# A change to a kernel

A Trainium2 kernel in raw Bass. Each change is traced through the code before it is run; then its result is given, and at the end why.

## The inputs

From the reference program:

~~~python
kernel_name = 'mk_seq_postln_d2_jaxref_r8_15b184'
~~~

The reference program's inputs, by name, type and shape:

~~~text
L0_attn_x: float32 [4, 1024, 128]
L0_attn_Wqkv: float32 [384, 128]
L0_attn_Wout: float32 [128, 128]
L0_ffn_Wg: float32 [8, 128]
L0_ffn_W1: float32 [8, 256, 128]
L0_ffn_W2: float32 [8, 256, 128]
L0_ffn_W3: float32 [8, 128, 256]
L1_attn_w_qkv: float32 [384, 128]
L1_attn_w_out: float32 [128, 128]
L1_attn_b_out: float32 [128]
L1_ffn_rW1: float32 [128, 256]
L1_ffn_rb1: float32 [256]
L1_ffn_rW2: float32 [256, 4]
L1_ffn_rb2: float32 [4]
L1_ffn_We1: float32 [4, 128, 512]
L1_ffn_be1: float32 [4, 512]
L1_ffn_We2: float32 [4, 512, 128]
L1_ffn_be2: float32 [4, 128]
~~~

## The kernel

This version passes the check below. Parts that the changes do not touch are left out, as marked.

~~~python
from contextlib import ExitStack
import numpy as np
import concourse.bass as bass
from concourse import mybir
ALU = mybir.AluOpType
ACT = mybir.ActivationFunctionType
AXX = mybir.AxisListType.X
F32 = mybir.dt.float32
F32R = mybir.dt.float32r
U32 = mybir.dt.uint32
P = 128
B, T, D, H = 4, 1024, 128, 16
DK = D // H
NTOK = B * T
CH = 512
TPC = CH // P
CPB = T // CH
KT = T // P
NT = NTOK // P
HG = 4
G = H // HG
NG = B * G
SLOT = 32
E0, F0 = 8, 256
E1, F1 = 4, 512
NH = E0 * F0 // P
# ... lines 27 to 30 left out
NS = 2
NP = 4
AHEAD = 3
VW = P + SLOT
# ... lines 35 to 38 left out
        for kt in range(KT if not causal else (qc + 1) * TPC):
# ... lines 40 to 44 left out
class Layer:
    def __init__(self, n, sem):
        self.n = n
# ... lines 48 to 67 stand in the diff
        self.v_staged = sem(f"l{n}_v_staged")
        self.scores_ready = sem(f"l{n}_scores_ready")
        self.exp_done = sem(f"l{n}_exp_done")
        self.act_hi = sem(f"l{n}_act_hi")
        self.dve_hi = sem(f"l{n}_dve_hi")
        self.dve_lo = sem(f"l{n}_dve_lo")
        self.pool_lo = sem(f"l{n}_pool_lo")
# ... lines 75 to 78 left out
        self.spare_free = sem(f"l{n}_spare_free")
        self.chain = sem(f"l{n}_chain")
        self.normed = sem(f"l{n}_normed")
# ... lines 82 to 100 stand in the diff
        if s < 0:
            return (i - 1, s + self.S) if prev else None
        if s >= self.S:
            return (i + 1, s - self.S) if nxt else None
        return i, s
class Chain:
    def __init__(self, eng, sem):
        self.eng, self.sem, self.base, self.n = eng, sem, 0, 0
    def at(self, base):
        self.base, self.n = base, 0
    def link(self, ins, apart=None):
        self.n += 1
        ins.then_inc(self.sem, 1)
        self.eng.wait_ge(self.sem, self.base + self.n)
        if apart is not None:
            self.eng.sem_inc(apart, 1)
def build_program(nc, d, out):
    with ExitStack() as ctx:
        def sb(name, shape, dt=F32):
            return ctx.enter_context(nc.sbuf_tensor(name, shape, dt))
        def sem(name):
            return ctx.enter_context(nc.semaphore(name))
        bank = [ctx.enter_context(nc.psum_tensor(f"bank{i}", [P, CH], F32)) for i in range(4)]
        score = [ctx.enter_context(nc.psum_tensor(f"score{i}", [P, 2, CH], F32)) for i in range(NS)]
        hbank = [score[0][:, 0, :], score[0][:, 1, :], score[1][:, 0, :], score[1][:, 1, :]]
        ident = sb("ident", [P, P])
        tri = sb("tri", [P, P])
        expert_row = sb("expert_row", [2 * E0, E0, P], F32R)
        iota8 = sb("iota8", [P, E0])
        w_qkv0 = sb("w_qkv0", [P, 3, P])
        w_qkv1 = sb("w_qkv1", [P, 5, P])
        w_o = [sb(f"w_o{n}", [P, D]) for n in range(2)]
        b_o1 = sb("b_o1", [P, D])
# ... lines 134 to 138 left out
        rb2 = sb("rb2", [P, E1])
        be1 = sb("be1", [P, NH])
        be2 = sb("be2", [2 * E0, D])
        x_tm = sb("x_tm", [P, NT, D])
        v_all = sb("v_all", [P, NT, D])
# ... lines 144 to 158 left out
        with ExitStack() as overlay:
            def osb(name, shape, dt=F32):
                return overlay.enter_context(nc.sbuf_tensor(name, shape, dt))
            k_st = [osb(f"k_st{p}", [P, HG, T], F32R) for p in range(2)]
            q_st = [osb(f"q_st{p}", [P, T], F32R) for p in range(2)]
            v_st = osb("v_st", v_st_shape, F32R)
            probs = [osb(f"probs{p}", [P, 2, CH]) for p in range(NP)]
            p_hi = [osb(f"p_hi{p}", [P, 2, CH], F32R) for p in range(NP)]
            p_lo = [osb(f"p_lo{p}", [P, 2, CH], F32R) for p in range(NP)]
            o_sb = osb("o_sb", [P, CH])
            o_lo = osb("o_lo", [P, TPC, HG, DK])
            o_sum = osb("o_sum", [P, TPC, HG, DK])
            o_rcp = osb("o_rcp", [P, TPC, HG])
            negmax_h = osb("negmax_h", [P, KT, HG, 2])
# ... lines 173 to 178 stand in the diff
            xt = [osb(f"xt{i}", [P, CH]) for i in range(2)]
            xt2 = xt[1]
            x_hi = [osb(f"x_hi{i}", [P, CH], F32R) for i in range(2)]
# ... lines 182 to 207 stand in the diff
        we2_loaded = sem("we2_loaded")
        rows_ready = sem("rows_ready")
        w_upper = sem("w_upper")
        w_lower = sem("w_lower")
# ... lines 212 to 220 stand in the diff
                self.x_turned = sem(f"st{n}_x_turned")
                self.xt_ready = sem(f"st{n}_xt_ready")
                self.qkv_ready = sem(f"st{n}_qkv_ready")
                self.halves_hi = sem(f"st{n}_halves_hi")
                self.halves_lo = sem(f"st{n}_halves_lo")
                self.v_saved = sem(f"st{n}_v_saved")
# ... lines 227 to 233 stand in the diff
                self.o_turned = sem(f"st{n}_o_turned")
                self.ot_ready = sem(f"st{n}_ot_ready")
# ... lines 236 to 269 left out
                    self.xt2_ready = sem("st1_xt2_ready")
                else:
# ... lines 272 to 283 stand in the diff
            return i // G, i % G
        def o_bank(L, qc):
            return bank[qc] if L.causal else bank[0]
        def pe_max_job(pe, L, i, p, m):
            qt, j, half = m // (HG * 2), m // 2 % HG, m % 2
            pe.wait_ge(L.smax_free, i * L.max_jobs + m + 1)
            nc.tensor.matmul(bank[1 + m % 2][:, :], q_st[p][:, qt * P:(qt + 1) * P],
# ... lines 291 to 298 stand in the diff
                                           negmax2[:, half * TPC + t, :], ident[:, :])
            last.then_inc(L.spare_ready, 1)
        def pe_norm(pe, L, chunk, job):
            pe.wait_ge(L.o_saved, chunk + 1)
            pe.wait_ge(L.spare_free, job + 1)
            for t in range(TPC):
                last = nc.tensor.transpose(bank[3][:, t * P:(t + 1) * P], o_sb[:, t * P:(t + 1) * P], ident[:, :])
            last.then_inc(L.spare_ready, 1)
        def pe_scores(pe, L, i, p, s):
            qc, kt, hp, q0, w, _ = L.steps[s]
            pe.wait_ge(L.exp_done, i * L.S + s + 1)
            for a in range(2):
                j = 2 * hp + a
# ... lines 312 to 370 stand in the diff
            with pe.Fori(0, NG // 2 - 1) as u:
# ... lines 372 to 378 stand in the diff
            act.wait_ge(L.pv_done, i * L.S + s + 1)
            nc.scalar.activation(probs[s % NP][:, :, 0:w], score[s % NS][:, :, 0:w], ACT.Exp,
                                 scale=SCALE).then_inc(L.exp_done, 1)
        def wait_probs(eng, L, i, s):
            if L.causal:
                eng.wait_ge(L.clip_done, i * L.S + s + 1)
            else:
                eng.wait_ge(L.exp_done, NS + i * L.S + s + 1)
        def act_hi(act, L, i, s):
            if L.hi_on[s] != "act":
                return
            w = L.steps[s][4]
# ... lines 391 to 402 stand in the diff
                    act_exp(act, L, *ahead)
# ... lines 404 to 418 stand in the diff
                    act_hi(act, L, 0, s)
            act_round(act, L, 0, 0, False, True)
            with act.Fori(0, NG // 2 - 1) as u:
# ... lines 422 to 425 left out
        def dve_clip(dve, L, i, s):
            qc, kt, hp, q0, w, _ = L.steps[s]
# ... lines 428 to 431 left out
            if q0 == kt * P:
                dve_chain[0].link(ins)
                ins = nc.vector.tensor_tensor(e[:, :, 0:P], e[:, :, 0:P],
# ... lines 435 to 450 left out
        def dve_norm(dve, L, job, tile, g):
            c = dve_chain[0]
            turned = bank[3][:, :].rearrange("p (t j c) -> p t j c", t=TPC, j=HG)
            dve.wait_ge(L.spare_ready, job + 1)
            nc.vector.reciprocal(o_rcp[:, :, :], turned[:, :, :, DK])
            c.link(nc.vector.tensor_copy(o_lo[:, :, :, :], turned[:, :, :, LO:LO + DK]))
            c.link(nc.vector.tensor_tensor(o_sum[:, :, :, :], turned[:, :, :, 0:DK], o_lo[:, :, :, :], ALU.add))
            dve.sem_inc(L.spare_free, 1)
            dst = o_tm[:, bass.ds(tile, TPC), bass.ds(g * HG * DK, HG * DK)].rearrange("p t (j c) -> p t j c", c=DK)
            nc.vector.tensor_tensor(dst, o_sum[:, :, :, :],
                                    o_rcp[:, :, :, None].broadcast_to([P, TPC, HG, DK]),
                                    ALU.mult).then_inc(L.normed, 1)
        def dve_max_job(dve, L, i, m):
            qt, j, half = m // (HG * 2), m // 2 % HG, m % 2
# ... lines 465 to 486 stand in the diff
                    nc.vector.tensor_copy(o_sb[:, :], o_bank(L, qc)[:, :]).then_inc(L.o_saved, 1)
                    dve.wait_ge(L.o_saved, CPB * i + qc + 1)
                    dve.sem_inc(L.o_free, 1)
                ahead = L.around(i, s + AHEAD, prev, nxt)
                if ahead:
# ... lines 492 to 516 stand in the diff
                dve_hi(dve, L, 0, s)
                if s < AHEAD - 1:
                    lower_half(dve, nc.vector, L, 0, s, "dve", L.dve_lo)
            dve_round(dve, L, 0, False, True)
            total = c.n
            per = links(L, True, True)
            with dve.Fori(0, NG // 2 - 1) as u:
                for k in range(2):
                    c.at(total + (2 * u + k) * per)
                    dve_round(dve, L, 2 * u + 1 + k, True, True)
                    assert c.n == per
# ... lines 528 to 534 stand in the diff
                "p t (j c) -> p (t j) c", c=DK)
            dst = v_st[:, kt, :].rearrange("p (j c) -> p j c", c=VW)
            nc.gpsimd.tensor_copy(dst[:, :, 0:DK], src).then_inc(v_upper, 1)
            pool.wait_ge(v_upper, L.n * NG * KT + KT * i + kt + 1)
            pool.sem_inc(apart_pool, 1)
            nc.gpsimd.tensor_tensor(dst[:, :, LO:LO + DK], src, dst[:, :, 0:DK].bitcast(F32),
                                    ALU.subtract).then_inc(L.v_staged, 1)
        def pool_round(pool, L, i, prev, nxt):
            for s in range(L.S):
                ahead = L.around(i, s + AHEAD - 1, prev, nxt)
                if ahead:
                    lower_half(pool, nc.gpsimd, L, *ahead, "pool", L.pool_lo)
                if nxt:
                    for kt in range(KT):
                        if L.v_used[kt] == s - 1 or (s == L.S - 1 and L.v_used[kt] == s):
# ... lines 550 to 555 stand in the diff
            pool.wait_ge(fills, FILLS + 2 * L.n + 1)
            nc.gpsimd.memset(v_st[:, :, :].bitcast(F32).rearrange("p t (j c) -> p t j c", c=VW)[:, :, :, DK:DK + 1],
                             1.0).then_inc(fills, 1)
            pool.wait_ge(fills, FILLS + 2 * L.n + 2)
# ... lines 560 to 567 left out
            pool_round(pool, L, NG - 1, True, False)
# ... lines 569 to 622 stand in the diff
        for pl, steps in ((plan[0], (1, 2, 3, 4, 5, 6, 7, 8, 10, 11, None, 12, 13, 14)),
# ... lines 624 to 626 left out
        SPC = NH
        n_exp = [E0, E1]
        def wait_used(eng, signal, count):
# ... lines 630 to 633 left out
        def pe_hidden(pe, st, c, par, n, layer):
# ... lines 635 to 639 left out
            for k in range(2 if layer == 0 else 1):
                for a, (w, x) in enumerate(((w_hi[k], x_hi[par]), (w_lo[k], x_hi[par]), (w_hi[k], x_lo[par]))):
                    last = nc.tensor.matmul(hbank[2 * k + n % 2], w[:, slice_of(n)], x[:, :], start=(a == 0),
# ... lines 643 to 1003 left out
        def pool_end(pool, st, layer):
# ... lines 1005 to 1011 left out
            for c in (2 * B - 2, 2 * B - 1):
                pc.at(2 + 2 * (2 * B - 2) + c - (2 * B - 2))
# ... lines 1014 to 1043 stand in the diff
                sp.dma_start(w_raw[k][:, :], d[name]).then_inc(raw_loaded[k], 16)
            sp.dma_start(rope_a[:, :], d["rope_a"]).then_inc(w_loaded, 16)
            sp.dma_start(rope_b[:, :], d["rope_b"]).then_inc(w_loaded, 16)
            st = stages[1]
            with sp.Fori(0, B) as b:
# ... lines 1049 to 1055 stand in the diff
            sp_attention(sp, layers[1])
            sp.wait_ge(layers[1].normed, CPB * NG)
            sp.dma_start(w_raw[0][:, :], d["we1"]).then_inc(raw_loaded[0], 16)
            sp.dma_start(we2[:, :, :], d["we2"]).then_inc(we2_loaded, 16)
            st = stages[2]
            with sp.Fori(0, 2 * B) as c:
                sp.wait_ge(st.norm2, c + 1)
                sp.dma_start(out_tiles[:, bass.ds(c * TPC, TPC), :], x_out[:, :, :]).then_inc(st.stored, 16)
                sp.wait_ge(st.stored, 16 * (c + 1))
# ... lines 1065 to 1074 stand in the diff
            pool_attention(pool, layers[1])
# ... lines 1076 to 1091 stand in the diff
            act.wait_ge(stages[1].done, 2 * B + 1)
            act_attention(act, layers[1])
            act_end(act, stages[2], 1)
        @block.vector
        def _(dve):
            for L in layers:
                dve.sem_inc(L.exp_done, NS)
                dve.sem_inc(L.pv_done, NP)
                dve.sem_inc(L.o_free, 2 if L.causal else 1)
                dve.sem_inc(L.spare_free, 1)
            dve.sem_inc(layers[1].smax_free, NS)
            for st in stages[1:]:
                dve.sem_inc(st.s_done, NS)
                dve.sem_inc(st.gbc_saved, 1)
# ... lines 1106 to 1127 stand in the diff
            dve_end(dve, stages[1], 0)
            dve.wait_ge(stages[1].done, 2 * B + 1)
            dve_attention(dve, layers[1])
            dve.wait_ge(layers[1].normed, CPB * NG)
# ... lines 1132 to 1147 stand in the diff
            pe.wait_ge(stages[1].done, 2 * B + 1)
            pe_attention(pe, layers[1])
            pe_end(pe, stages[2], 1)
_IN_NAMES = ["x", "ident", "tri", "expert_row", "iota8", "w_qkv0", "w_qkv1", "w_o0", "w_o1", "rope_a",
             "rope_b", "b_o1", "wg", "w1", "w2", "w3", "rw1", "rb1", "rw2", "rb2", "we1", "be1", "we2", "be2"]
def _layout(i):
# ... lines 1154 to 1162 left out
    o["iota8"] = np.tile(np.arange(E0, dtype=f), (P, 1))
# ... lines 1164 to 1172 left out
    o["rope_a"] = c(np.tile(np.concatenate([cos, sin]), (H, 1)))
    o["rope_b"] = c(np.tile(np.concatenate([-sin, cos]), (H, 1)))
# ... lines 1175 to 1201 left out
~~~

## The check

Each version is built for the chip and then run in the instruction-level simulator with its race detector on. The run must end, and the outputs must be finite and agree with the reference within bounds. A version can fail by a data race, a semaphore race, a deadlock, NaN or inf, wrong values, a read of memory that it has not written, or a refusal by the build. The simulator fills memory that was never written with NaN and refuses most reads of bytes that still belong to an earlier tile.

## Change 1, to the kernel above

~~~diff
--- before.py
+++ after.py
@@ -48,20 +48,24 @@
         self.causal = n == 0
         self.steps = steps_of(self.causal)
         self.S = len(self.steps)
+        self.loads = 4 * HG if self.causal else 2 * HG + 2
         assert self.S % NP == 0 and self.S % NS == 0
         self.last = [s for s, x in enumerate(self.steps) if x[5]]
         if self.causal:
-            self.hi_on = ["act"] * self.S
+            self.hi_on = ["dve" if s % 6 == 2 else "act" for s in range(self.S)]
             self.lo_on = ["pool" if s % 2 else "dve" for s in range(self.S)]
         else:
-            self.hi_on = ["dve" if s > 25 and s % 2 else "act" for s in range(self.S)]
-            self.lo_on = ["pool" if s <= 25 and s % 4 else "dve" for s in range(self.S)]
+            self.hi_on = ["act"] * self.S
+            self.lo_on = ["pool" if s % 4 else "dve" for s in range(self.S)]
+        self.whole = [s for s in range(self.S) if s % 4 == 0] if self.causal else []
+        for s in self.whole:
+            self.hi_on[s] = self.lo_on[s] = None
         self.norm_prev, self.norm_0 = 2, self.last[0] + 3
-        self.max_from = 1
-        self.turn = [] if self.causal else [24, 25]
-        self.jobs0 = 1 + len(self.turn)
-        self.jobs = 2 + len(self.turn)
         self.max_jobs = 0 if self.causal else KT * HG * 2
+        self.max_step = 10
+        self.turn_here = None if self.causal else 11
+        self.turn_next = None if self.causal else 27
+        self.jobs = 2 if self.causal else 4
         self.v_used = [max(s for s, x in enumerate(self.steps) if x[1] == kt) for kt in range(KT)]
         self.stacks_loaded = [sem(f"l{n}_stacks_loaded{p}") for p in range(2)]
         self.zeroed = sem(f"l{n}_zeroed")
@@ -82,19 +86,25 @@
         if self.causal:
             self.clip_done = sem(f"l{n}_clip_done")
         else:
-            self.aug_loaded = [sem(f"l{n}_aug_loaded{p}") for p in range(2)]
+            self.aug_loaded = [[sem(f"l{n}_aug_loaded{p}{h}") for h in range(CPB)] for p in range(2)]
             self.smax_ready = sem(f"l{n}_smax_ready")
             self.smax_free = sem(f"l{n}_smax_free")
             self.negmax_ready = sem(f"l{n}_negmax_ready")
-    def spare_base(self, i):
-        return self.jobs0 + len(self.turn) + self.jobs * (i - 1)
-    def max_jobs_at(self, s):
-        if self.causal or s < self.max_from:
-            return range(0)
-        k = s - self.max_from
-        per = self.turn[0] - self.max_from
-        return range(min(self.max_jobs * k // per, self.max_jobs),
-                     min(self.max_jobs * (k + 1) // per, self.max_jobs))
+    def job_norm_prev(self, i):
+        return self.jobs * i - (1 if self.causal else 0)
+    def job_turn_here(self, i):
+        return self.jobs * i + 1
+    def job_norm_0(self, i):
+        return self.jobs * i + (0 if self.causal else 2)
+    def job_turn_next(self, i):
+        return self.jobs * i + 3
+    def max_jobs_at(self, s, nxt):
+        if self.causal:
+            return []
+        first = 2 * (s - self.max_step)
+        if first < 0:
+            return [(0, first + k + 2 * self.S) for k in range(2)]
+        return [(1, first + k) for k in range(2)] if nxt else []
     def count(self, on, who, i, s):
         return i * on.count(who) + on[:s + 1].count(who)
     def around(self, i, s, prev, nxt):
@@ -173,6 +183,8 @@
             negmax = osb("negmax", [P, KT, HG])
             negmax2 = osb("negmax2", [P, KT, 2 * HG])
             negmax_t = osb("negmax_t", [2 * HG, T], F32R)
+            ones_t = osb("ones_t", [HG, T])
+            zeros_t = osb("zeros_t", [HG, T])
         with ExitStack() as overlay:
             xs = [osb(f"xs{i}", [P, TPC, D]) for i in range(2)]
             x_out = osb("x_out", [P, TPC, D])
@@ -182,26 +194,28 @@
             x_lo = [osb(f"x_lo{i}", [P, CH], F32R) for i in range(2)]
             os_ = osb("os_", [P, TPC, D])
             ot = osb("ot", [P, CH])
-            rope_a = osb("rope_a", [P, T])
-            rope_b = osb("rope_b", [P, T])
             gate_bc = [osb(f"gate_bc{i}", [P, CH]) for i in range(2)]
             act_s = [osb(f"act_s{i}", [P, CH]) for i in range(2)]
             lin_u = [osb(f"lin_u{i}", [P, CH]) for i in range(2)]
             hid = [osb(f"hid{i}", [P, CH]) for i in range(2)]
             y_sb = osb("y_sb", [P, CH])
             res = [osb(f"res{i}", [P, TPC, D]) for i in range(2)]
-            rot = [osb(f"rot{i}", [P, CH]) for i in range(4)]
-            qk_hi = [osb(f"qk_hi{i}", [P, CH]) for i in range(2)]
-            qk_lo = [osb(f"qk_lo{i}", [P, CH]) for i in range(2)]
-            rh = osb("rh", [P, 2, CH])
+            qk_hi = [osb(f"qk_hi{i}", [P, CH]) for i in range(4)]
+            qk_lo = [osb(f"qk_lo{i}", [P, CH]) for i in range(4)]
             expert_raw = osb("expert_raw", [2 * E0, E0, P])
             gate_t = osb("gate_t", [2 * E0, CH], F32R)
             w_raw = [osb(f"w_raw{k}", [P, NH * P]) for k in range(2)]
             w_hi = [osb(f"w_hi{k}", [P, NH * P], F32R) for k in range(2)]
             w_lo = [osb(f"w_lo{k}", [P, NH * P], F32R) for k in range(2)]
-            we2 = osb("we2", [P, NH, P])
-        q_scr = [nc.dram_tensor(f"q_scr{n}", [B, 4, P, T], F32, kind="Internal").ap() for n in range(2)]
-        k_scr = [nc.dram_tensor(f"k_scr{n}", [B, 4, P, T], F32, kind="Internal").ap() for n in range(2)]
+            with ExitStack() as layer_only:
+                rope_a = layer_only.enter_context(nc.sbuf_tensor("rope_a", [P, T], F32))
+                rope_b = layer_only.enter_context(nc.sbuf_tensor("rope_b", [P, T], F32))
+                rot = [layer_only.enter_context(nc.sbuf_tensor(f"rot{i}", [P, CH], F32)) for i in range(4)]
+            with ExitStack() as layer_only:
+                rh = layer_only.enter_context(nc.sbuf_tensor("rh", [P, 2, CH], F32))
+                we2 = layer_only.enter_context(nc.sbuf_tensor("we2", [P, NH, P], F32))
+        q_scr = [nc.dram_tensor(f"q_scr{n}", [B, 2 + n, P, T], F32, kind="Internal").ap() for n in range(2)]
+        k_scr = [nc.dram_tensor(f"k_scr{n}", [B, 2 + n, P, T], F32, kind="Internal").ap() for n in range(2)]
         const_loaded = sem("const_loaded")
         w_loaded = sem("w_loaded")
         raw_loaded = [sem(f"raw_loaded{k}") for k in range(2)]
@@ -212,9 +226,10 @@
         fills = sem("fills")
         apart = sem("apart")
         v_upper = sem("v_upper")
-        FILLS = 3
+        FILLS = 1
         apart_pool = sem("apart_pool")
-        ones_stored = sem("ones_stored")
+        first_loaded = sem("first_loaded")
+        ones_loaded = sem("ones_loaded")
         layers = [Layer(n, sem) for n in range(2)]
         class Stage:
             def __init__(self, n):
@@ -227,7 +242,8 @@
                 self.stored = sem(f"st{n}_stored")
                 self.done = sem(f"st{n}_done")
                 if n == 0:
-                    self.x_in = sem("st0_x_in")
+                    self.x_in = [sem(f"st0_x_in{p}") for p in range(2)]
+                    self.pair_stored = [sem(f"st0_pair_stored{p}") for p in range(2)]
                     return
                 self.norm = sem(f"st{n}_norm")
                 self.o_in = sem(f"st{n}_o_in")
@@ -272,12 +288,12 @@
                     self.rh_ready = sem("st2_rh_ready")
         stages = [Stage(n) for n in range(3)]
         block = ctx.enter_context(nc.Block())
-        CONSTS = [(ident, "ident"), (tri, "tri"),
-                  (iota8, "iota8"), (w_qkv0, "w_qkv0"), (w_o[0], "w_o0"), (w_o[1], "w_o1")]
+        FIRST = [(ident, "ident"), (w_qkv0, "w_qkv0")]
+        CONSTS = [(tri, "tri"), (iota8, "iota8"), (w_o[0], "w_o0"), (w_o[1], "w_o1"), (expert_raw, "expert_row")]
         WEIGHTS = [(w_qkv1, "w_qkv1"), (wg, "wg"), (w3, "w3"), (rw1, "rw1"), (rb1, "rb1"), (rw2, "rw2"),
                    (be1, "be1"), (be2, "be2")]
-        ALL_CONSTS = 16 * (len(CONSTS) + 2)
-        ALL_W = 16 * (len(WEIGHTS) + 4)
+        ALL_CONSTS = 16 * len(CONSTS)
+        ALL_W = 16 * (len(WEIGHTS) + 5)
         x_tiles = d["x"].rearrange("(t p) c -> p t c", p=P)
         out_tiles = out.rearrange("(t p) c -> p t c", p=P)
         def bg(i):
@@ -291,8 +307,7 @@
                              k_st[p][:, j, half * CH:(half + 1) * CH],
                              start=True, stop=True).then_inc(L.smax_ready, 1)
         def pe_turn(pe, L, i, half, job):
-            if half == 0:
-                pe.wait_ge(L.negmax_ready, i + 1)
+            pe.wait_ge(L.negmax_ready, CPB * i + half + 1)
             pe.wait_ge(L.spare_free, job + 1)
             for t in range(TPC):
                 last = nc.tensor.transpose(bank[3][0:2 * HG, t * P:(t + 1) * P],
@@ -312,59 +327,65 @@
                 last = nc.tensor.matmul(score[s % NS][:, a, 0:w], k_st[p][:, j, kt * P:(kt + 1) * P],
                                         q_st[p][:, q0:q0 + w], start=True, stop=True)
             last.then_inc(L.scores_ready, 1)
-        def pe_loaded(pe, L, i, p):
-            if L.causal:
-                pe.wait_ge(L.stacks_loaded[p], 16 * 2 * HG * (i // 2 + 1))
-            else:
-                pe.wait_ge(L.aug_loaded[p], 16 * 2 * (i // 2 + 1))
+        def pe_loaded(pe, L, i, p, s):
+            if L.causal and s == 0:
+                pe.wait_ge(L.stacks_loaded[p], 16 * L.loads * (i // 2 + 1))
+            if not L.causal and s in (0, L.S // CPB):
+                pe.wait_ge(L.aug_loaded[p][s // (L.S // CPB)], 16 * 2 * (i // 2 + 1))
         def pe_values(pe, L, i, s):
             qc, kt, hp, q0, w, last_step = L.steps[s]
-            if L.hi_on[s] == "act":
-                pe.wait_ge(L.act_hi, L.count(L.hi_on, "act", i, s))
-            lo = L.dve_lo if L.lo_on[s] == "dve" else L.pool_lo
-            pe.wait_ge(lo, L.count(L.lo_on, L.lo_on[s], i, s))
+            if s in L.whole:
+                wait_probs(pe, L, i, s)
+            else:
+                if L.hi_on[s] == "act":
+                    pe.wait_ge(L.act_hi, L.count(L.hi_on, "act", i, s))
+                lo = L.dve_lo if L.lo_on[s] == "dve" else L.pool_lo
+                pe.wait_ge(lo, L.count(L.lo_on, L.lo_on[s], i, s))
             if hp == 0 and L.steps.index([x for x in L.steps if x[1] == kt][0]) == s:
                 pe.wait_ge(L.v_staged, KT * i + kt + 1)
             if kt == 0 and hp == 0:
                 pe.wait_ge(L.o_free, CPB * i + qc + 1)
             for a in range(2):
                 j = 2 * hp + a
-                for k, half in enumerate((p_hi, p_lo)):
+                v = v_st[:, kt, j * P:(j + 1) * P]
+                parts = [(v.bitcast(F32), probs)] if s in L.whole else [(v, p_hi), (v, p_lo)]
+                for k, (v, part) in enumerate(parts):
                     last = nc.tensor.matmul(o_bank(L, qc)[:, q0 - qc * CH:q0 - qc * CH + w],
-                                            v_st[:, kt, j * P:(j + 1) * P], half[s % NP][:, a, 0:w],
+                                            v, part[s % NP][:, a, 0:w],
                                             start=(kt == 0 and j == 0 and k == 0),
-                                            stop=(last_step and a == 1 and k == 1))
+                                            stop=(last_step and a == 1 and part is parts[-1][1]))
             last.then_inc(L.pv_done, 1)
         def pe_round(pe, L, i, p, prev, nxt):
-            base = L.spare_base(i) if prev else len(L.turn)
-            n0 = 1 if prev else 0
             for s in range(L.S):
                 ahead = L.around(i, s + AHEAD, prev, nxt)
                 if ahead:
-                    if ahead[1] == 0:
-                        pe_loaded(pe, L, ahead[0], 1 - p)
-                    pe_scores(pe, L, ahead[0], p if s + AHEAD < L.S else 1 - p, ahead[1])
+                    ap = p if s + AHEAD < L.S else 1 - p
+                    pe_loaded(pe, L, ahead[0], ap, ahead[1])
+                    pe_scores(pe, L, ahead[0], ap, ahead[1])
+                jobs = L.max_jobs_at(s, nxt)
+                for k, m in jobs[:1]:
+                    if m == 0:
+                        pe.wait_ge(L.stacks_loaded[1 - p], 16 * L.loads * ((i + 1) // 2 + 1))
+                    pe_max_job(pe, L, i + k, (1 - p) if k else p, m)
                 pe_values(pe, L, i, s)
-                if nxt:
-                    if s == L.max_from and not L.causal:
-                        pe.wait_ge(L.stacks_loaded[1 - p], 16 * 2 * HG * ((i + 1) // 2 + 1))
-                    for m in L.max_jobs_at(s):
-                        pe_max_job(pe, L, i + 1, 1 - p, m)
+                for k, m in jobs[1:]:
+                    pe_max_job(pe, L, i + k, (1 - p) if k else p, m)
                 if prev and s == L.norm_prev:
-                    pe_norm(pe, L, CPB * i - 1, base)
+                    pe_norm(pe, L, CPB * i - 1, L.job_norm_prev(i))
+                if s == L.turn_here:
+                    pe_turn(pe, L, i, 1, L.job_turn_here(i))
                 if s == L.norm_0:
-                    pe_norm(pe, L, CPB * i, base + n0)
-                if nxt and s in L.turn:
-                    h = L.turn.index(s)
-                    pe_turn(pe, L, i + 1, h, base + n0 + 1 + h)
+                    pe_norm(pe, L, CPB * i, L.job_norm_0(i))
+                if nxt and s == L.turn_next:
+                    pe_turn(pe, L, i + 1, 0, L.job_turn_next(i))
         def pe_attention(pe, L):
-            pe.wait_ge(L.stacks_loaded[0], 16 * 2 * HG)
+            pe.wait_ge(L.stacks_loaded[0], 16 * L.loads)
             if not L.causal:
-                for m in range(L.max_jobs):
+                pe.wait_ge(ones_loaded, 16 * 2 * HG)
+                for m in range(first_max_jobs(L)):
                     pe_max_job(pe, L, 0, 0, m)
-                for h in range(2):
-                    pe_turn(pe, L, 0, h, h)
-            pe_loaded(pe, L, 0, 0)
+                pe_turn(pe, L, 0, 0, 0)
+            pe_loaded(pe, L, 0, 0, 0)
             for s in range(AHEAD):
                 pe_scores(pe, L, 0, 0, s)
             pe_round(pe, L, 0, 0, False, True)
@@ -372,7 +393,9 @@
                 pe_round(pe, L, 2 * u + 1, 1, True, True)
                 pe_round(pe, L, 2 * u + 2, 0, True, True)
             pe_round(pe, L, NG - 1, 1, True, False)
-            pe_norm(pe, L, CPB * NG - 1, L.spare_base(NG - 1) + 2)
+            pe_norm(pe, L, CPB * NG - 1, L.job_norm_prev(NG))
+        def first_max_jobs(L):
+            return 2 * (L.S - L.max_step)
         def act_exp(act, L, i, s):
             w = L.steps[s][4]
             act.wait_ge(L.scores_ready, i * L.S + s + 1)
@@ -391,12 +414,13 @@
             wait_probs(act, L, i, s)
             nc.scalar.activation(p_hi[s % NP][:, :, 0:w], probs[s % NP][:, :, 0:w],
                                  ACT.Copy).then_inc(L.act_hi, 1)
-        def act_turn(act, L, half, job):
+        def act_turn(act, L, i, p, half, job):
+            if not isinstance(i, int) or i > 0:
+                act.wait_ge(L.aug_loaded[1 - p][half], 32 * ((i - 1) // 2 + 1))
             act.wait_ge(L.spare_ready, job + 1)
             nc.scalar.activation(negmax_t[:, half * CH:(half + 1) * CH], bank[3][0:2 * HG, :],
                                  ACT.Copy).then_inc(L.spare_free, 1)
         def act_round(act, L, i, p, prev, nxt):
-            base = (L.spare_base(i) + 2) if prev else len(L.turn) + 1
             for s in range(L.S):
                 ahead = L.around(i, s + AHEAD, prev, nxt)
                 if ahead:
@@ -404,15 +428,13 @@
                 ahead = L.around(i, s + AHEAD - (1 if L.causal else 0), prev, nxt)
                 if ahead:
                     act_hi(act, L, *ahead)
-                if nxt and s in L.turn:
-                    h = L.turn.index(s)
-                    if h == 0:
-                        act.wait_ge(L.aug_loaded[p], 32 * (i // 2 + 1))
-                    act_turn(act, L, h, base + h)
+                if s == L.turn_here:
+                    act_turn(act, L, i, p, 1, L.job_turn_here(i))
+                if nxt and s == L.turn_next:
+                    act_turn(act, L, i + 1, 1 - p, 0, L.job_turn_next(i))
         def act_attention(act, L):
             if not L.causal:
-                act_turn(act, L, 0, 0)
-                act_turn(act, L, 1, 1)
+                act_turn(act, L, 0, 0, 0, 0)
             for s in range(AHEAD):
                 act_exp(act, L, 0, s)
                 if not L.causal or s < AHEAD - 1:
@@ -465,22 +487,26 @@
             dve.wait_ge(L.smax_ready, i * L.max_jobs + m + 1)
             nc.vector.tensor_reduce(negmax_h[:, qt, j, half:half + 1], bank[1 + m % 2][:, :], AXX, ALU.max,
                                     negate=True).then_inc(L.smax_free, 1)
-        def dve_negmax(dve, L, i):
-            dve.wait_ge(L.smax_free, NS + (i + 1) * L.max_jobs)
+        def dve_negmax(dve, L, i, half):
+            q = slice(half * TPC, (half + 1) * TPC)
+            dve.wait_ge(L.smax_free, NS + i * L.max_jobs + (half + 1) * (L.max_jobs // CPB))
             c = dve_chain[0]
-            c.link(nc.vector.tensor_tensor(negmax[:, :, :], negmax_h[:, :, :, 0], negmax_h[:, :, :, 1], ALU.min))
-            c.link(nc.vector.tensor_copy(negmax2[:, :, 0:HG].bitcast(F32R), negmax[:, :, :]))
-            nc.vector.tensor_tensor(negmax2[:, :, HG:2 * HG].bitcast(F32R), negmax[:, :, :],
-                                    negmax2[:, :, 0:HG], ALU.subtract).then_inc(L.negmax_ready, 1)
+            c.link(nc.vector.tensor_tensor(negmax[:, q, :], negmax_h[:, q, :, 0], negmax_h[:, q, :, 1], ALU.min))
+            c.link(nc.vector.tensor_copy(negmax2[:, q, 0:HG].bitcast(F32R), negmax[:, q, :]))
+            nc.vector.tensor_tensor(negmax2[:, q, HG:2 * HG].bitcast(F32R), negmax[:, q, :],
+                                    negmax2[:, q, 0:HG], ALU.subtract).then_inc(L.negmax_ready, 1)
+        def dve_max_step(dve, L, i, jobs):
+            for k, m in jobs:
+                dve_max_job(dve, L, i + k, m)
+                if (m + 1) % (L.max_jobs // CPB) == 0:
+                    dve_negmax(dve, L, i + k, (m + 1) // (L.max_jobs // CPB) - 1)
         def clips(L, steps):
             return sum(L.causal and L.steps[s][3] == L.steps[s][1] * P for s in steps)
         def links(L, prev, nxt):
-            n = 2 * (1 + prev) + (2 if nxt and not L.causal else 0)
+            n = 2 * (1 + prev) + (0 if L.causal else 2 * (1 + nxt))
             return n + clips(L, range(0 if nxt else AHEAD, L.S))
         def dve_round(dve, L, i, prev, nxt):
             b, g = bg(i)
-            base = L.spare_base(i) if prev else len(L.turn)
-            n0 = 1 if prev else 0
             for s, (qc, kt, hp, q0, w, last_step) in enumerate(L.steps):
                 if last_step:
                     dve.wait_ge(L.pv_done, NP + i * L.S + s + 1)
@@ -492,25 +518,20 @@
                     if L.causal:
                         dve_clip(dve, L, *ahead)
                     dve_hi(dve, L, *ahead)
+                dve_max_step(dve, L, i, L.max_jobs_at(s, nxt)[:1])
                 ahead = L.around(i, s + AHEAD - 1, prev, nxt)
                 if ahead:
                     lower_half(dve, nc.vector, L, *ahead, "dve", L.dve_lo)
-                if nxt:
-                    for m in L.max_jobs_at(s):
-                        dve_max_job(dve, L, i + 1, m)
-                        if m == L.max_jobs - 1:
-                            dve_negmax(dve, L, i + 1)
+                dve_max_step(dve, L, i, L.max_jobs_at(s, nxt)[1:])
                 if prev and s == L.norm_prev:
                     pb, pg = bg(i - 1)
-                    dve_norm(dve, L, base, pb * KT + TPC, pg)
+                    dve_norm(dve, L, L.job_norm_prev(i), pb * KT + TPC, pg)
                 if s == L.norm_0:
-                    dve_norm(dve, L, base + n0, b * KT, g)
+                    dve_norm(dve, L, L.job_norm_0(i), b * KT, g)
         def dve_attention(dve, L):
             c = dve_chain[0] = Chain(dve, L.chain)
             if not L.causal:
-                for m in range(L.max_jobs):
-                    dve_max_job(dve, L, 0, m)
-                dve_negmax(dve, L, 0)
+                dve_max_step(dve, L, 0, [(0, m) for m in range(first_max_jobs(L))])
             for s in range(AHEAD):
                 if L.causal:
                     dve_clip(dve, L, 0, s)
@@ -528,7 +549,7 @@
             total += (NG - 2) * per
             c.at(total)
             dve_round(dve, L, NG - 1, True, False)
-            dve_norm(dve, L, L.spare_base(NG - 1) + 2, (B - 1) * KT + TPC, G - 1)
+            dve_norm(dve, L, L.job_norm_prev(NG), (B - 1) * KT + TPC, G - 1)
         def pool_stage_v(pool, L, i, kt):
             b, g = bg(i)
             src = v_all[:, bass.ds(b * KT + kt, 1), bass.ds(g * HG * DK, HG * DK)].rearrange(
@@ -550,6 +571,11 @@
                             pool.wait_ge(L.pv_done, NP + i * L.S + L.v_used[kt] + 1)
                             pool_stage_v(pool, L, i + 1, kt)
         def pool_attention(pool, L):
+            if not L.causal:
+                nc.gpsimd.memset(ones_t[:, :], 1.0)
+                nc.gpsimd.memset(zeros_t[:, :], 0.0)
+                for p in range(2):
+                    nc.gpsimd.memset(q_st[p][:, :].bitcast(F32), 0.0)
             for p in range(2):
                 nc.gpsimd.memset(k_st[p][:, :, :].bitcast(F32), 0.0).then_inc(L.zeroed, 1)
             nc.gpsimd.memset(v_st[:, :, :].bitcast(F32), 0.0).then_inc(fills, 1)
@@ -569,54 +595,90 @@
         def sp_load_stacks(sp, L, i, p):
             b, g = bg(i)
             for j in range(HG):
-                r = slice(SLOT * j, SLOT * (j + 1))
-                for scr, dst in ((k_scr, k_st[p][r, j, :]), (q_scr, q_st[p][r, :])):
-                    src = scr[L.n][bass.ds(b, 1), :, bass.ds(g * HG * DK + j * DK, DK), :]
-                    sp.dma_start(dst.bitcast(F32),
-                                 src.rearrange("b t c n -> (b t) c n")).then_inc(L.stacks_loaded[p], 16)
-        def sp_load_aug(sp, L, i, p):
-            sp.wait_ge(L.spare_free, 1 + (len(L.turn) if isinstance(i, int) and i == 0
-                                          else L.spare_base(i)))
+                def halves(scr, first, n):
+                    return scr[L.n][bass.ds(b, 1), first:first + n, bass.ds(g * HG * DK + j * DK, DK), :].rearrange(
+                        "b t c n -> (b t) c n")
+                r = SLOT * j
+                if L.causal:
+                    for t in range(2):
+                        rt = slice(r + 2 * DK * t, r + 2 * DK * (t + 1))
+                        sp.dma_start(k_st[p][rt, j, :].bitcast(F32), halves(k_scr, 0, 2)).then_inc(L.stacks_loaded[p], 16)
+                        sp.dma_start(q_st[p][rt, :].bitcast(F32),
+                                     halves(q_scr, t, 1).broadcast_to([2, DK, T])).then_inc(L.stacks_loaded[p], 16)
+                else:
+                    rt = slice(r, r + 3 * DK)
+                    sp.dma_start(k_st[p][rt, j, :].bitcast(F32), halves(k_scr, 0, 3)).then_inc(L.stacks_loaded[p], 16)
+                    sp.dma_start(q_st[p][rt, :].bitcast(F32), halves(q_scr, 0, 3)).then_inc(L.stacks_loaded[p], 16)
+            if not L.causal:
+                for k in range(2):
+                    sp.dma_start(aug_rows(p, k), zeros_t[:, :]).then_inc(L.stacks_loaded[p], 16)
+        def aug_rows(p, k):
+            r = 3 * DK + k
+            return q_st[p][r:r + SLOT * (HG - 1) + 1:SLOT, :].bitcast(F32)
+        def sp_load_aug(sp, L, i, p, half):
+            first = isinstance(i, int) and i == 0
+            job = L.job_turn_here(i) if half else 0 if first else L.job_turn_next(i - 1)
+            sp.wait_ge(L.spare_free, 1 + job + 1)
+            q = slice(half * CH, (half + 1) * CH)
             for k in range(2):
-                r = 3 * DK + k
-                sp.dma_start(q_st[p][r:r + SLOT * (HG - 1) + 1:SLOT, :].bitcast(F32),
-                             negmax_t[k * HG:(k + 1) * HG, :].bitcast(F32)).then_inc(L.aug_loaded[p], 16)
+                sp.dma_start(aug_rows(p, k)[:, q],
+                             negmax_t[k * HG:(k + 1) * HG, q].bitcast(F32)).then_inc(L.aug_loaded[p][half], 16)
         def sp_attention(sp, L):
-            sp.wait_ge(L.zeroed, 1)
-            sp_load_stacks(sp, L, 0, 0)
-            sp.wait_ge(L.zeroed, 2)
-            sp_load_stacks(sp, L, 1, 1)
-            if not L.causal:
-                sp_load_aug(sp, L, 0, 0)
-            if not L.causal:
-                sp_load_aug(sp, L, 1, 1)
+            for p in range(2):
+                sp.wait_ge(L.zeroed, p + 1)
+                if not L.causal:
+                    for j in range(HG):
+                        r = SLOT * j + 3 * DK
+                        sp.dma_start(k_st[p][r:r + 2, j, :].bitcast(F32), ones_t[0:2, :]).then_inc(ones_loaded, 16)
+                sp_load_stacks(sp, L, p, p)
+            if L.causal:
+                for t, name in WEIGHTS:
+                    sp.dma_start(t[tuple(slice(None) for _ in t.shape)], d[name]).then_inc(w_loaded, 16)
+                sp.dma_start(x_tm[:, :, :], x_tiles).then_inc(w_loaded, 16)
+                sp.dma_start(b_o1[:, :], d["b_o1"].broadcast_to([P, D])).then_inc(w_loaded, 16)
+                sp.dma_start(rb2[:, :], d["rb2"].broadcast_to([P, E1])).then_inc(w_loaded, 16)
+            else:
+                sp_load_aug(sp, L, 0, 0, 0)
+                sp_load_aug(sp, L, 0, 0, 1)
+                sp_load_aug(sp, L, 1, 1, 0)
             with sp.Fori(0, NG // 2 - 1) as u:
                 for k in range(2):
                     i = 2 * u + 2 + k
                     sp.wait_ge(L.scores_ready, (i - 1) * L.S)
                     sp_load_stacks(sp, L, i, k)
                     if not L.causal:
-                        sp_load_aug(sp, L, i, k)
+                        sp_load_aug(sp, L, i - 1, 1 - k, 1)
+                        sp_load_aug(sp, L, i, k, 0)
+            if not L.causal:
+                sp_load_aug(sp, L, NG - 1, 1, 1)
         def pe_turn_tiles(dst, src):
             for t in range(TPC):
                 last = nc.tensor.transpose(dst[:, t * P:(t + 1) * P], src[:, t, :], ident[:, :])
             return last
-        def pe_qkv(st, w, x):
+        def pe_qkv(st, w, x, par):
             for a in range(2):
-                nc.tensor.matmul(hbank[a], w[:, a, :], x[:, :], start=True, stop=True)
+                nc.tensor.matmul(hbank[2 * par + a], w[:, a, :], x[:, :], start=True, stop=True)
             for t in range(TPC):
-                last = nc.tensor.matmul(bank[0][:, t * P:(t + 1) * P], x[:, t * P:(t + 1) * P], w[:, 2, :],
+                last = nc.tensor.matmul(bank[par][:, t * P:(t + 1) * P], x[:, t * P:(t + 1) * P], w[:, 2, :],
                                         start=True, stop=True)
             last.then_inc(st.qkv_ready, 1)
         def sp_store_halves(sp, st, n, c, b, hh):
             sp.wait_ge(st.halves_lo, 2 * (c + 1))
             sp.wait_ge(st.halves_hi, 2 * (c + 1))
-            for a, scr, order in ((0, q_scr, "hhll" if n == 0 else "hhl"), (1, k_scr, "hlhl" if n == 0 else "hlh")):
+            for a, scr, order in ((0, q_scr, "hhl"), (1, k_scr, "hlh")):
                 for t, what in enumerate(order):
                     src = qk_hi[a] if what == "h" else qk_lo[a]
                     dst = scr[n][bass.ds(b, 1), t, :, hh * CH:(hh + 1) * CH].rearrange("b c n -> (b c) n")
                     sp.dma_start(dst, src[:, :]).then_inc(st.stored, 16)
-        STORES = [8 * 16, 6 * 16]
+        STORES = 6 * 16
+        def sp_store_pair(sp, st, c, b, hh):
+            sp.wait_ge(st.halves_lo, 2 * (c + 1))
+            sp.wait_ge(st.halves_hi, 2 * (c + 1))
+            for a, scr in ((0, q_scr), (1, k_scr)):
+                for t, half in enumerate((qk_hi, qk_lo)):
+                    dst = scr[0][bass.ds(b, 1), t, :, hh * CH:(hh + 1) * CH].rearrange("b c n -> (b c) n")
+                    sp.dma_start(dst, half[2 * hh + a][:, :]).then_inc(st.pair_stored[hh], 16)
+        PAIR = 4 * 16
         class Beside:
             pass
         plan = [Beside(), Beside()]
@@ -1014,30 +1076,27 @@
                 pool_back(pool, pc, st, c, layer)
         @block.sync
         def _(sp):
+            def load_x(c):
+                sp.dma_start(xs[c % 2][:, :, :], x_tiles[:, bass.ds(c * TPC, TPC), :]).then_inc(st.x_in[c % 2], 16)
+            st = stages[0]
+            for t, name in FIRST:
+                sp.dma_start(t[tuple(slice(None) for _ in t.shape)], d[name]).then_inc(first_loaded, 16)
+            load_x(0)
+            load_x(1)
             for t, name in CONSTS:
                 sp.dma_start(t[tuple(slice(None) for _ in t.shape)], d[name]).then_inc(const_loaded, 16)
-            sp.dma_start(expert_raw[:, :, :], d["expert_row"]).then_inc(const_loaded, 16)
-            sp.dma_start(x_tm[:, :, :], x_tiles).then_inc(const_loaded, 16)
-            for t, name in WEIGHTS:
-                sp.dma_start(t[tuple(slice(None) for _ in t.shape)], d[name]).then_inc(w_loaded, 16)
-            sp.dma_start(b_o1[:, :], d["b_o1"].broadcast_to([P, D])).then_inc(w_loaded, 16)
-            sp.dma_start(rb2[:, :], d["rb2"].broadcast_to([P, E1])).then_inc(w_loaded, 16)
-            sp.wait_ge(fills, FILLS)
-            for b in range(B):
-                for hh in range(2):
-                    sp.dma_start(k_scr[1][b, 3, :, hh * CH:(hh + 1) * CH],
-                                 gate_bc[0][:, :]).then_inc(ones_stored, 16)
-                    sp.dma_start(q_scr[1][b, 3, :, hh * CH:(hh + 1) * CH],
-                                 gate_bc[1][:, :]).then_inc(ones_stored, 16)
-            sp.wait_ge(ones_stored, 16 * 4 * B)
-            st = stages[0]
-            with sp.Fori(0, B) as b:
+            with sp.Fori(0, B - 1) as b:
                 for hh in range(2):
                     c = 2 * b + hh
+                    sp_store_pair(sp, st, c, b, hh)
                     sp.wait_ge(st.x_turned, c + 1)
-                    sp.dma_start(xs[0][:, :, :], x_tiles[:, bass.ds(c * TPC, TPC), :]).then_inc(st.x_in, 16)
-                    sp_store_halves(sp, st, 0, c, b, hh)
-            sp.wait_ge(st.stored, STORES[0] * 2 * B)
+                    sp.dma_start(xs[hh][:, :, :],
+                                 x_tiles[:, bass.ds((c + 2) * TPC, TPC), :]).then_inc(st.x_in[hh], 16)
+            for hh in range(2):
+                sp_store_pair(sp, st, 2 * (B - 1) + hh, B - 1, hh)
+            for hh in range(2):
+                sp.wait_ge(st.pair_stored[hh], PAIR * (B + 1))
+            sp.sem_inc(st.done, 1)
             sp_attention(sp, layers[0])
             sp.wait_ge(layers[0].normed, CPB * NG)
             for k, name in enumerate(("w1", "w2")):
@@ -1049,7 +1108,7 @@
                 for hh in range(2):
                     c = 2 * b + hh
                     sp_store_halves(sp, st, 1, c, b, hh)
-                    sp.wait_ge(st.stored, STORES[1] * (c + 1))
+                    sp.wait_ge(st.stored, STORES * (c + 1))
                     sp.wait_ge(st.v_saved, c + 1)
                     sp.wait_ge(st.x_kept, c + 1)
                     sp.sem_inc(st.done, 1)
@@ -1065,10 +1124,10 @@
                 sp.sem_inc(st.done, 1)
         @block.gpsimd
         def _(pool):
-            nc.gpsimd.memset(gate_bc[0][:, :], 1.0).then_inc(fills, 1)
-            nc.gpsimd.memset(gate_bc[1][:, :], 0.0).then_inc(fills, 1)
             nc.gpsimd.memset(mhalf[:, :], -0.5).then_inc(fills, 1)
-            pool.wait_ge(stages[0].done, 2 * B + 1)
+            pool.wait_ge(rows_ready, 1)
+            pool.wait_ge(stages[0].done, 1)
+            pool.wait_ge(stages[0].v_saved, 2 * B + 2)
             pool_attention(pool, layers[0])
             pool_end(pool, stages[1], 0)
             pool.wait_ge(stages[1].done, 2 * B + 1)
@@ -1076,16 +1135,21 @@
             pool_end(pool, stages[2], 1)
         @block.scalar
         def _(act):
+            st = stages[0]
+            with act.Fori(0, B) as u:
+                for par in range(2):
+                    c = 2 * u + par
+                    act.wait_ge(st.x_turned, c + 1)
+                    nc.scalar.activation(xt[par][:, :], bank[3 - par][:, :], ACT.Copy).then_inc(st.xt_ready, 1)
+                    act.wait_ge(st.qkv_ready, c + 1)
+                    act.wait_ge(st.pair_stored[par], PAIR * (u + 1))
+                    for a in range(2):
+                        nc.scalar.activation(qk_hi[2 * par + a][:, :].bitcast(F32R), hbank[2 * par + a],
+                                             ACT.Copy).then_inc(st.halves_hi, 1)
             act.wait_ge(const_loaded, ALL_CONSTS)
             nc.scalar.activation(expert_row[:, :, :], expert_raw[:, :, :], ACT.Copy).then_inc(rows_ready, 1)
-            st = stages[0]
-            with act.Fori(0, 2 * B) as c:
-                act.wait_ge(st.x_turned, c + 2)
-                nc.scalar.activation(xt[0][:, :], bank[3][:, :], ACT.Copy).then_inc(st.xt_ready, 1)
-                act.wait_ge(st.qkv_ready, c + 1)
-                act.wait_ge(st.done, c + 1)
-                for a in range(2):
-                    nc.scalar.activation(qk_hi[a][:, :].bitcast(F32R), hbank[a], ACT.Copy).then_inc(st.halves_hi, 1)
+            act.wait_ge(rows_ready, 1)
+            act.wait_ge(stages[0].done, 1)
             act_attention(act, layers[0])
             act.wait_ge(w_loaded, ALL_W)
             act_end(act, stages[1], 0)
@@ -1106,22 +1170,24 @@
                 dve.sem_inc(st.y_saved, 1)
                 dve.sem_inc(st.done, 1)
             dve.sem_inc(stages[1].u_done, NS)
-            dve.sem_inc(stages[0].x_turned, 1)
-            dve.sem_inc(stages[0].done, 1)
-            dve.wait_ge(const_loaded, ALL_CONSTS)
+            for par in range(2):
+                dve.sem_inc(stages[0].pair_stored[par], PAIR)
+            dve.sem_inc(stages[0].v_saved, 2)
             dve.wait_ge(fills, FILLS)
             st = stages[0]
-            with dve.Fori(0, 2 * B) as c:
-                dve.wait_ge(st.qkv_ready, c + 1)
-                for a in range(2):
-                    dve.wait_ge(st.halves_hi, 2 * c + a + 1)
-                    nc.vector.tensor_tensor(qk_lo[a][:, :].bitcast(F32R), hbank[a], qk_hi[a][:, :],
-                                            ALU.subtract).then_inc(st.halves_lo, 1)
-                nc.vector.tensor_copy(v_all[:, bass.ds(c * TPC, TPC), :],
-                                      bank[0][:, :].rearrange("p (t c) -> p t c", c=D)).then_inc(st.v_saved, 1)
-                dve.wait_ge(st.stored, STORES[0] * (c + 1))
-                dve.wait_ge(st.v_saved, c + 1)
-                dve.sem_inc(st.done, 1)
+            with dve.Fori(0, B) as u:
+                for par in range(2):
+                    c = 2 * u + par
+                    dve.wait_ge(st.qkv_ready, c + 1)
+                    for a in range(2):
+                        dve.wait_ge(st.halves_hi, 2 * c + a + 1)
+                        nc.vector.tensor_tensor(qk_lo[2 * par + a][:, :].bitcast(F32R), hbank[2 * par + a],
+                                                qk_hi[2 * par + a][:, :], ALU.subtract).then_inc(st.halves_lo, 1)
+                    nc.vector.tensor_copy(v_all[:, bass.ds(c * TPC, TPC), :],
+                                          bank[par][:, :].rearrange("p (t c) -> p t c", c=D)).then_inc(st.v_saved, 1)
+            dve.wait_ge(const_loaded, ALL_CONSTS)
+            dve.wait_ge(rows_ready, 1)
+            dve.wait_ge(stages[0].done, 1)
             dve_attention(dve, layers[0])
             dve.wait_ge(w_loaded, ALL_W)
             dve.wait_ge(layers[0].normed, CPB * NG)
@@ -1132,16 +1198,18 @@
             dve_end(dve, stages[2], 1)
         @block.tensor
         def _(pe):
+            pe.wait_ge(first_loaded, 16 * len(FIRST))
+            st = stages[0]
+            with pe.Fori(0, B) as u:
+                for par in range(2):
+                    c = 2 * u + par
+                    pe.wait_ge(st.x_in[par], 16 * (u + 1))
+                    pe_turn_tiles(bank[3 - par], xs[par]).then_inc(st.x_turned, 1)
+                    pe.wait_ge(st.xt_ready, c + 1)
+                    pe.wait_ge(st.v_saved, c + 1)
+                    pe_qkv(st, w_qkv0, xt[par], par)
+            pe.wait_ge(st.v_saved, 2 * B + 2)
             pe.wait_ge(const_loaded, ALL_CONSTS)
-            pe.wait_ge(fills, FILLS)
-            st = stages[0]
-            with pe.Fori(0, 2 * B) as c:
-                pe.wait_ge(st.x_in, 16 * (c + 1))
-                pe_turn_tiles(bank[3], xs[0]).then_inc(st.x_turned, 1)
-                pe.wait_ge(st.xt_ready, c + 1)
-                pe.wait_ge(st.done, c + 1)
-                pe_qkv(st, w_qkv0, xt[0])
-            pe.wait_ge(st.v_saved, 2 * B)
             pe_attention(pe, layers[0])
             pe.wait_ge(w_loaded, ALL_W)
             pe_end(pe, stages[1], 0)
~~~

### Trace

1. The diff, in order.
 - Layer: `loads` (16 causal, 10 otherwise), `hi_on`/`lo_on`, new `whole` steps, `max_step = 10`, `turn_here = 11`, `turn_next = 27`, job numbering, `aug_loaded[p][h]`.
 - Buffers: `ones_t`, `zeros_t`; four `qk_hi`/`qk_lo`; `rope_*`, `rot` share an inner overlay with `rh`, `we2`; scratch tensors have 2+n planes.
 - Semaphores: `FILLS` 1, `first_loaded`, `ones_loaded`, `x_in[2]`, `pair_stored[2]`.
 - Attention on PE, ACT, DVE, POOL and SP: split negmax, whole steps, half aug loads, zero and one rows.
 - Stage 0: double-buffered on bank 0/1, bank 2/3, `hbank` 0..3, `xs`, `xt`.
 - Loads: `w_loaded` DMAs move into layer 0's `sp_attention`.

2. Stage 0, banks and buffers. Chunk c with par = c%2 transposes into `bank[3 - par]`, projects into `hbank[2*par + a]` and `bank[par]`. PE at c waits `x_in[par] >= 16*(u+1)`, turns, waits `xt_ready >= c+1`, then `v_saved >= c+1`. `v_saved` is seeded with 2, so c = 2 needs 3: chunk 0's V copy is done. DVE executes that copy after the chunk's two `halves_lo` subtractions. ACT's halves reads precede those by `halves_hi` waits. Is `bank[3-par]` free at turn c = 2? PE passed `xt_ready >= 1` at c = 0, meaning ACT's copy finished. `xt[0]` rewrite at c = 2 follows `x_turned >= 3`; that turn is behind PE's chunk-0 projection in order, and ACT itself waited `qkv_ready >= 1` in trip 0. Closed.

3. Stage 0, SP. `sp_store_pair` waits `halves_lo`, `halves_hi >= 2*(c+1)`, stores four tiles into `pair_stored[hh]`, then waits `x_turned >= c+1` and loads `xs[hh]` for c+2. Fori runs b = 0..2, loading chunks 2..7, and two pairs follow. ACT waits `pair_stored[par] >= PAIR*(u+1)`: seed 64, u = 1 needs 128, the first pair complete. Could two store groups on one semaphore mix? Pair u+1 starts only after `halves_hi` from ACT, itself behind pair u's full count. DVE's `qk_lo` write waits `halves_hi`, behind the same ACT wait. Final wait 64*5 = 320 equals the seed plus 4*64. `x_in[hh]` has one load in flight: the next follows `x_turned`. Closed.

4. Stage 0 seeds. `dve.sem_inc(stages[0].v_saved, 2)` runs before `dve.wait_ge(fills, FILLS)` with one increment from `mhalf`. POOL issues that memset first and waits afterwards, so no cycle. PE starts at c = 0 needing 1, met by the seed. DVE's `v_saved` total is 2+8 = 10 = `2*B + 2`. `done` for stage 0 gets one SP increment; the removed DVE increments were the others. Closed.

5. `expert_row`: ACT waits ALL_CONSTS = 16*5, matching the list of five now containing `expert_raw`. POOL, DVE and ACT wait `rows_ready`. Is `expert_raw` overwritten by attention's overlay only afterwards? POOL's zeroing waits rows_ready; SP's stacks wait `zeroed`. PE's score writes follow the stacks. Closed.

6. Overlays: are `x_tm`, `w_qkv1`, `b_o1`, `rb2` outside the overlay? `x_tm`, `b_o1`, `rb2` are printed above it; the declarations of some WEIGHTS are in left-out lines. ALL_W = 16*(8+5): eight weights, `x_tm`, `b_o1`, `rb2` are 11, plus `rope_a` and `rope_b` make 13. The increments agree. `x_tm` formerly counted in CONSTS; its readers come after `wait_ge(w_loaded, ALL_W)` on ACT, PE and DVE. POOL has no such printed wait before `pool_end`; the body is left out. `we2` and `rh` lie over `rope`/`rot`: SP loads `we2` after layer 1's `normed`, when stage 1 is over. Layer 1's attention overlay starts at the same base and ends separately; no conflict from the inner stacks.

7. Causal stacks. K rows per head j: two blocks of 2*DK = 16 rows at 32j and 32j+16, each from planes 0..1 (h, l). Q rows for t get plane t repeated twice. Products: kh*qh, kl*qh, kh*ql, kl*ql: complete. `halves(q_scr, t, 1)` has shape [1*1, 8, 1024] after `(b t) c n`, broadcast to [2, 8, T], against a 16-row destination; element counts agree, 16*1024. Loads: 4 heads * 2 t * 2 = 16 = `4 * HG`. Counts `16*L.loads*(i//2+1)` follow. With SLOT 32 and four blocks of 8 rows, all q_st rows are written.

8. Layer 1 stacks. K planes "hlh", Q planes "hhl", rows 32j..32j+23; rows 24, 25 of K hold ones from `ones_t[0:2, :]`; `ones_t` has 4 partitions. K rows 26..31 are zero by POOL's memset. Q rows 24, 25 are zeroed through `aug_rows(p, k)` from `zeros_t` at each stack load, rows 26..31 by the new memset. Loads 2*4+2 = 10 = `2*HG + 2`. POOL's memsets of ones, zeros and q_st carry no increment; the `zeroed` increment is on the following POOL memset of k_st. The Trainium skill says the Q7 cores start the next instruction independently, but a completed instruction requires all eight cores, each in order; so the k_st memset's completion covers the earlier ones. The first `zeroed` comes after both q_st memsets. Closed.

 The ones DMA runs beside the stack DMAs on distinct rows. PE waits `ones_loaded >= 16*8` once. Both p are included. K's ones are never rewritten. Closed.

9. Zeros against aug: for the max jobs of pair i, Q rows 24, 25 should be zero, yet aug half 0 may be loaded while half-1 max jobs run. Half 0 covers columns 0..511, query tiles qt 0..3. Jobs: m = qt*8 + j*2 + half, 64 in all, the first half 0..31. S for layer 1 is 2*8*2 = 32, assuming the two-head steps of `hp`. `first_max_jobs` = 2*(32-10) = 44. Jobs 0..43 of pair i+1 run at steps 10..31, the remaining 44..63 at s 0..9 of the next round (`first + k + 64`: s = 0 gives 44, s = 9 gives 63). So at m = 31 (s = 25) negmax half 0 is ready; turn_next at 27. Jobs beyond 31 read q columns 512 up, not written by half 0's aug. Half 1's turn is at s = 11 of its own round, needing m = 63 at s = 9. Scores for qc = 1 begin at step 16, issued ahead at 13. Aug half 1 is waited at ahead step 16. `pe_max_job` for i+1 reads `k_st[1-p]` with stacks loaded at m == 0, s = 10.

 Does SP reach stack i+1 by then? SP loads stack i after `scores_ready >= (i-1)*S`, that is once pair i-2's scores are done. The order in its loop: stack i, aug(i-1, half 1), aug(i, half 0). Aug(i-1, 1) waits turn_here(i-1) in round i-1; stack i is issued first. Round i-1's max jobs for i need stack i, loaded after pair i-2's scores. Before the loop: aug(0,0), aug(0,1), aug(1,half 0), then i = 2. Consistent.

10. Are pair i-2's max reads of q_st[p]/k_st[p] done when stack i overwrites? Pair i-2's last jobs run at s = 9 of its round, before its final scores at step 28. And PE order puts them earlier; `scores_ready` at the last score matmul follows in-order completion. Closed.

11. negmax_t halves. `act_turn` writes half 1 of i after `aug_loaded[1-p][half] >= 32*((i-1)//2+1)`, i.e. pair i-1's same half consumed. Called for i+1 with `1 - p`: inside, 1-(1-p) = p, pair i's buffer. Within the Fori i is an expression; `2*u+1-1` halves evenly. For round 0, `act_turn(i+1=1)`, waits aug_loaded[0][0] >= 32. Good. `isinstance` skip at i = 0. Closed.

 Spare jobs: layer 1 round i: norm_prev 4i, turn_here 4i+1, norm_0 4i+2, turn_next 4i+3; the initial turn is job 0, and round 0 has no norm_prev, so contiguous. PE order by step: norm_prev at 2, turn_here 11, norm_0 at last[0]+3 = 18, turn_next 27. Matches. Final: job_norm_prev(16) = 64; round 15 lacks turn_next, job 63, so the jobs 61, 62 are followed by 64. The count: total jobs before are 1 (job 0) + rounds. Round 15 uses 60, 61, 62; the next available is 63.

12. That difference matters. `pe_norm` for the tail waits `spare_free >= 64 + 1 = 65`. Seed 1 plus 63 completed jobs (0..62) gives 64. Is NG 16? B = 4, H = 16, HG = 4, G = 4, NG = 16, jobs*NG = 64. Round 15 is `pe_round(pe, L, NG - 1, 1, True, False)`, so `nxt` is false and `if nxt and s == L.turn_next` skips job 63. No other printed line increments `spare_free`: `act_turn`, `dve_norm` and the seed of 1. Recheck the numbering: round 0 uses 1, 2, 3; round 1 uses 4, 5, 6, 7; round 14 uses 56..59; round 15 uses 60, 61, 62. So `spare_free` stops at 1 + 63 = 64.

13. The causal layer for contrast: jobs = 2, job_norm_prev(i) = 2i-1, norm_0 = 2i; round 15 uses 29, 30; tail job 31. Contiguous. Only layer 1 skips one.

14. Consequence in layer 1: PE waits for 65, never met, so the last `spare_ready` never arrives. DVE's tail `dve_norm` waits `spare_ready >= 65` as well, and `normed` stays short of `CPB*NG` = 32; SP and DVE wait on it. Nothing later can raise `spare_free`: ACT's own attention ends without it.

15. Remaining: whole steps read `v.bitcast(F32)` against `probs`, whose reuse by exp waits `pv_done`; `wait_probs` for the causal layer uses `clip_done`. PE's wait suffices. A forecast of deadlock at the tail of layer 1 rests on integers alone and holds on every schedule, ahead of any weaker doubt about left-out lines.

Verdict before the run: it deadlocks (chance of passing: 4 in 100).

### Result

The version deadlocked.

~~~text
DeadlockException: Deadlock detected!
simulate(): machine quiescent with 28 timeline(s) still parked — deadlock:
  core 0 I-12925: parked on SemWait { wait: SyncWait { sync_type: semaphore, id: 146, ant_name: Some("l1_spare_free"), wait_mode: sem_ge_imm, wait_value: Some(65), wait_reg: None }, receive_overhead_ns: 29 }
  core 0 I-1967: parked on SemWait { wait: SyncWait { sync_type: semaphore, id: 244, ant_name: Some("st2_stats"), wait_mode: sem_ge_imm, wait_value: Some(1), wait_reg: None }, receive_overhead_ns: 8 }
  core 0 I-3946: parked on SemWait { wait: SyncWait { sync_type: semaphore, id: 102, ant_name: Some("raw_loaded0"), wait_mode: sem_ge_imm, wait_value: Some(32), wait_reg: None }, receive_overhead_ns: 8 }
[cut]
~~~

## Trying a fix

Step 12 names it: `l1_spare_free` parked at 65 is the tail `pe_norm` given job 64, while the count stops at 64. `raw_loaded0` short of 32 follows through `normed`. Both tail calls need `L.jobs * NG - 1`: 63, and the causal 31 unchanged. The list is cut.

~~~diff
--- before.py
+++ after.py
@@ -394,5 +394,5 @@
                 pe_round(pe, L, 2 * u + 2, 0, True, True)
             pe_round(pe, L, NG - 1, 1, True, False)
-            pe_norm(pe, L, CPB * NG - 1, L.job_norm_prev(NG))
+            pe_norm(pe, L, CPB * NG - 1, L.jobs * NG - 1)
         def first_max_jobs(L):
             return 2 * (L.S - L.max_step)
@@ -550,5 +550,5 @@
             c.at(total)
             dve_round(dve, L, NG - 1, True, False)
-            dve_norm(dve, L, L.job_norm_prev(NG), (B - 1) * KT + TPC, G - 1)
+            dve_norm(dve, L, L.jobs * NG - 1, (B - 1) * KT + TPC, G - 1)
         def pool_stage_v(pool, L, i, kt):
             b, g = bg(i)
~~~

PE's tail now waits for `spare_free` 64, which the seed and jobs 0 to 62 supply; DVE waits for `spare_ready` 64, which the tail's own increment completes. `normed` can reach 32 and release SP. No semaphore, buffer or loop total changes. The remaining risk is a fault hidden until now in stage 2, where `we2` and `rh` take over the bytes of `rope_a`, `rope_b` and `rot`, or in the final values. Chance of passing: 85 in 100.

The patched version passed the check.

The run confirms the forecast: the tails on PE and DVE now meet their counts, and stage 2 ends with values within bounds, so no further fault showed in the simulator; the patched version was not run on a chip. The patch cures the numbering on both engines, adds no wait and gives up no part of the change. No printed line shows another place to mend.

## Why change 1 failed

The rule comes from the code: a `wait_ge` ends only if the increments of its semaphore reach its value, so a job number has to be the count of jobs really done before it. The older kernel kept to this in the tail with `L.spare_base(NG - 1) + 2`, which is 61 + 2 = 63 in layer 1. A chip would hang too, since no instruction can raise the count (not run).

The trace in hindsight. Step 12 decided it, and its count holds; step 13 rightly clears the causal layer. Step 6 left the declarations of some WEIGHTS and the body of `pool_end` open, and steps 9 and 11 took 32 steps and `last[0]` = 15 with `steps_of` left out. The pass of the patched version settles these doubts for the simulator.

To carry over. When a change renumbers jobs by a closed formula per round, run it for the first and the last round, where `prev` or `nxt` is false and a job is skipped, and compare each wait that follows, the tail call's included, with the increments really made.
